# A change to a kernel

A Trainium2 kernel in raw Bass. Each change is traced through the code before it is run; then its result is given, and at the end why.

## The inputs

From the reference program:

~~~python
kernel_name = 'mk_decoder_preln_d2_seqx_r8_40bdb0'
~~~

The reference program's inputs, by name, type and shape:

~~~text
x: float32 [64, 128, 128]
ctx_1024: float32 [64, 120, 128]
mask_1x1xSxS2_ik0: int32 [1, 1, 128, 120]
L0_attn_wq: float32 [128, 128]
L0_attn_bq: float32 [128]
L0_attn_wk: float32 [128, 128]
L0_attn_bk: float32 [128]
L0_attn_wv: float32 [128, 128]
L0_attn_bv: float32 [128]
L0_attn_wp: float32 [128, 128]
L0_attn_bp: float32 [128]
L0_xattn_Wq: float32 [128, 128]
L0_xattn_bq: float32 [128]
L0_xattn_Wk: float32 [128, 128]
L0_xattn_bk: float32 [128]
L0_xattn_Wv: float32 [128, 128]
L0_xattn_bv: float32 [128]
L0_xattn_Wo: float32 [128, 128]
L0_xattn_bo: float32 [128]
L0_ffn_weight: float32 [128, 128]
L1_attn_Wq: float32 [128, 128]
L1_attn_Wk: float32 [128, 128]
L1_attn_Wv: float32 [128, 128]
L1_attn_Wo: float32 [128, 128]
L1_attn_bo: float32 [128]
L1_attn_proj: float32 [16, 32, 8]
L1_xattn_Wq: float32 [128, 128]
L1_xattn_bq: float32 [128]
L1_xattn_Wk: float32 [128, 128]
L1_xattn_bk: float32 [128]
L1_xattn_Wv: float32 [128, 128]
L1_xattn_bv: float32 [128]
L1_xattn_Wo: float32 [128, 128]
L1_xattn_bo: float32 [128]
L1_ffn_gate_w: float32 [64, 128]
L1_ffn_gate_bias: float32 [64]
L1_ffn_Wg: float32 [64, 88, 128]
L1_ffn_Wu: float32 [64, 88, 128]
L1_ffn_Wd: float32 [64, 128, 88]
L1_ffn_Sg: float32 [176, 128]
L1_ffn_Su: float32 [176, 128]
L1_ffn_Sd: float32 [128, 176]
~~~

## The kernel

This version passes the check below. Parts that the changes do not touch are left out, as marked.

~~~python
from contextlib import ExitStack
import concourse.bass as bass
import numpy as np
from concourse import mybir
from concourse.alu_op_type import AluOpType as ALU
ACT = mybir.ActivationFunctionType
F32 = mybir.dt.float32
F32R = mybir.dt.float32r
BF16 = mybir.dt.bfloat16
I32 = mybir.dt.int32
AX = mybir.AxisListType.X
P = 128
NSEQ = 64
SK = 120
# ... lines 15 to 20 stand in the diff
M = 32
E, I, TOPK, NG, TOPG = 64, 88, 8, 8, 4
REGION = NSEQ * P
# ... lines 24 to 28 left out
SCALE = DH ** -0.5
LN_EPS, FAV_EPS = 1e-5, 1e-6
ROUTED = 2.5
GONE = -3.0e38
CONSTS = [("ident", P), ("causal", P), ("causal_t", P), ("upper", P), ("rope_c", 2 * P), ("rope_s", 2 * P),
          ("blocks", H * DA), ("first_slot", E), ("last_tile", E), ("tile_no", TCOLS), ("expert", E), ("before", NG * NG)]
BIASES = [("qkv0", 3 * P), ("o0", P), ("q_x0", P), ("ctx", 4 * P), ("o_x0", P), ("o_f", P), ("q_x1", P), ("o_x1", P),
          ("gate", E)]
WEIGHTS = [("qkv0", 3 * P), ("o0", P), ("q_x0", P), ("ctx", 4 * P), ("o_x0", P), ("ffn", P), ("qkv_f", 3 * P),
           ("proj_f", H * M), ("o_f", P), ("q_x1", P), ("o_x1", P), ("gate", E), ("shared_gu", 4 * I)]
def columns(parts):
    at, n = {}, 0
    for name, w in parts:
        at[name] = (n, n + w)
        n += w
    return at, n
def build(nc, x_d, ctx_d, mask_d, const_d, bias_d, weight_d, wgu_d, wdown_d, sdown_d, out_d,
# ... lines 46 to 49 left out
    with ExitStack() as ctx:
# ... lines 51 to 54 left out
        wide = ctx.enter_context(nc.psum_tensor("wide", [P, 2, 2, 4, P], F32))
        bank = ctx.enter_context(nc.psum_tensor("bank", [P, G, 512], F32))
# ... lines 57 to 71 left out
        causal4 = sb("causal4", [P, 4, P], BF16)
        causal4_t = sb("causal4_t", [P, 4, P], BF16)
        mask_i = sb("mask_i", [P, SK], I32)
        maskb = sb("maskb", [P, SK], BF16)
        mask4 = sb("mask4", [P, 4, SK], BF16)
        mask4_t = sb("mask4_t", [SK, 4, P], BF16)
        seen = sb("seen", [P, SK])
# ... lines 79 to 91 left out
        def sa(name, shape, dt=F32):
            return first.enter_context(nc.sbuf_tensor(name, shape, dt))
        x_in = sa("x_in", [P, G, P])
        ctx_in = sa("ctx_in", [SK, G, P])
        x = sa("x", [P, G, P])
        xb = sa("xb", [P, G, P])
        stats = sa("stats", [P, G, 6])
        mv = sa("mv", [P, G, 2])
        lnv = sa("lnv", [P, G])
        rstd = sa("rstd", [P, G])
# ... lines 102 to 110 stand in the diff
        kt = sa("kt", [P, G, 4, P], F32R)
        v = sa("v", [P, G, H, DA])
        qpad = sa("qpad", [P, G, H, PAD])
        qt = sa("qt", [P, G, 4, P], F32R)
        pt = sa("pt", [P, 2, H, P])
        pt_flat = pt[:, :, :, :].rearrange("p a h c -> p (a h c)")
        phi = pt_flat.rearrange("p (b i c) -> p b i c", b=G, i=2)
# ... lines 118 to 148 stand in the diff
        w_down = sb("w_down", [I, E * P])
        tok = sb("tok", [P, TU, P])
        tok_t = sb("tok_t", [P, 4, P])
# ... lines 152 to 159 left out
        which = sb("which", [P, TCOLS])
# ... lines 161 to 176 left out
        own = sb("own", [P, 2, P])
# ... lines 178 to 181 left out
        s_hid_t = sb("s_hid_t", [I, 2, 2 * P])
        got = sb("got", [P, 2, TOPK, P])
        acc = sb("acc", [P, 2, P])
# ... lines 185 to 191 stand in the diff
        def per_stream(name):
            return [sem(f"{name}_{st}") for st in range(2)]
        loads, setup, setup_pe, mask_t = sem("loads"), sem("setup"), sem("setup_pe"), sem("mask_t")
# ... lines 195 to 198 left out
        dve_own, pool_own = per_stream("dve_own"), per_stream("pool_own")
# ... lines 200 to 208 left out
        def at(it, b=B2 - 1, k=0, K=1):
            return (it * K + k) * B2 + b + 1 + B2
        def before(it, b, k=0, K=1):
            return (it * K + k) * B2 + b + 1
# ... lines 213 to 220 left out
        def plain(eng):
            eng.sem_inc(carried, 1)
# ... lines 223 to 233 left out
        def turns(eng, layer0, layer1):
            def turn(it):
                weave((layer0(0, it), BEATS0), (layer1(1, it - 1), BEATS1))
                weave((layer1(0, it), BEATS1), (layer0(1, it), BEATS0))
# ... lines 238 to 248 left out
        def _(sp):
            def load(st, turn):
                src = bass.ds(turn * G + st * B2, B2)
                dst = slice(st * B2, st * B2 + B2)
                sp.dma_start(x_in[:, dst, :], x_d[src].rearrange("s t f -> t s f")).then_inc(x_loaded[st], 16)
                sp.dma_start(ctx_in[:, dst, :], ctx_d[src].rearrange("s t f -> t s f")).then_inc(c_loaded[st], 16)
            def load_next(st, it):
                sp.wait_ge(S[st]["ln"], at(it, B2 - 1, 0, 6))
                plain(sp)
                sp.wait_ge(S[st]["xb"], at(it, B2 - 1, 0, 4))
                plain(sp)
                sp.wait_ge(S[st]["ctx_t"], at(it))
                plain(sp)
                load(st, it + 1)
            def store(st, it):
                dst = bass.ds(it * G + st * B2, B2)
                src = slice(st * B2, st * B2 + B2)
                sp.wait_ge(S[st]["res"], at(it, B2 - 1, 4, 5))
                plain(sp)
                sp.dma_start(res_d[dst].rearrange("s t f -> t s f"), x[:, src, :]).then_inc(res_out[st], 16)
                sp.wait_ge(S[st]["ln"], at(it, B2 - 1, 5, 6))
                plain(sp)
                sp.dma_start(ln_d[dst].rearrange("s t f -> t s f"), ln_r[:, src, :]).then_inc(ln_out[st], 16)
# ... lines 272 to 279 left out
            sp.wait_ge(setup_pe, 1)
# ... lines 281 to 343 left out
        def _(pe):
            ahead(pe, "pe")
            pe.wait_ge(setup, 1)
            pe.transpose(bank[0:SK, 0, 0:P // 2].bitcast(BF16), maskb[:, :], identb[:, :]).then_inc(mask_t, 1)
            pe.wait_ge(setup, 2)
            def turn(out, in_, n_in):
                return pe.transpose(out, in_, ident[0:n_in, 0:n_in])
            def norm_t(st, it, k, freed, src=ln):
                for b in range(B2):
# ... lines 353 to 355 left out
                    turn(bank[:, q, 0:P], src[:, q, :], P).then_inc(S[st]["lnt_mm"], 1)
            def through(st, it, k, weight, width, name):
                for b in range(B2):
                    q = st * B2 + b
                    pe.wait_ge(S[st]["ln_t"], at(it, b, k, 6))
                    pe.matmul(bank[:, q, 0:width], ln_t[:, q, :], weight, start=True, stop=True).then_inc(S[st][name], 1)
            def keys_t(st, it, k, sk, freed, n_freed):
                for b in range(B2):
                    q = st * B2 + b
                    pe.wait_ge(S[st]["klo"], at(it, b, k, 3))
                    pe.wait_ge(S[st][freed], n_freed(b))
                    for g in range(4):
                        mm = turn(bank[:, q, g * sk:(g + 1) * sk],
                                  kpad[0:sk, q, 4 * g:4 * g + 4, :].rearrange("p h c -> p (h c)"), sk)
                    mm.then_inc(S[st]["kt_mm"], 1)
            def queries_t(st, it, ready, n_ready, free, n_free):
                for b in range(B2):
                    q = st * B2 + b
                    pe.wait_ge(S[st][ready], n_ready(b))
                    pe.wait_ge(S[st][free], n_free(b))
                    for g in range(4):
# ... lines 377 to 383 stand in the diff
                    for half in range(2):
                        if not half:
                            pe.wait_ge(sems["qt"], at(it, b, 2 * a, 6))
                        if b or half:
                            pe.wait_ge(sems["max"], half_at(it, a, b, half) - 1)
                        else:
                            pe.wait_ge(sems["exp"], half_at(it, a, 0, 0) - 1)
                        for c in range(2):
                            if mask is not None:
                                pe.matmul(wide[:, st, c, :, 0:sk], identb[:, :], mask, start=True, stop=False,
                                          skip_group_check=True)
                        for g in range(4):
                            for c in range(2):
                                j = 32 * (2 * half + c)
                                mm = pe.matmul(wide[:, st, c, g, 0:sk], qt[j:j + 3 * DH, q, g, :],
                                               keys[j:j + 3 * DH, q, g, 0:sk], start=mask is None, stop=True,
                                               skip_group_check=True)
                        mm.then_inc(sems["sc_mm"], 1)
# ... lines 402 to 404 left out
                for b in range(B2):
                    q = st * B2 + b
                    for half in range(2):
                        if not half:
                            pe.wait_ge(sems["qt"], at(it, b, 2 * a + 1, 6))
                        if b or half:
                            pe.wait_ge(sems["exp"], half_at(it, a, b, half) - 1)
                        else:
                            pe.wait_ge(sems["max"], half_at(it, a, 1, 1))
                        for c in range(2):
                            if mask_turned is not None:
                                pe.matmul(wide[0:sk, st, c, :, :], identb[0:sk, 0:sk], mask_turned, start=True,
                                          stop=False, skip_group_check=True)
                        for g in range(4):
                            for c in range(2):
                                j = 32 * (2 * half + c)
                                mm = pe.matmul(wide[0:sk, st, c, g, :], keys[j:j + 3 * DH + 1, q, g, 0:sk],
                                               qt[j:j + 3 * DH + 1, q, g, :], start=mask_turned is None, stop=True,
# ... lines 423 to 443 stand in the diff
                sems = S[st]
                if not opening(it):
                    pe.wait_ge(routed[st], 3 * it - 1)
                for b in range(B2):
                    q = st * B2 + b
                    pe.wait_ge(c_loaded[st], 16 * it + 16)
                    turn(bank[:, q, 0:SK], ctx_in[:, q, :], SK).then_inc(sems["ctx_mm0"], 1)
                yield
                for b in range(B2):
                    q = st * B2 + b
                    pe.wait_ge(sems["ctx_t"], at(it, b))
                    pe.matmul(bank[0:SK, q, :], ctx_t[:, q, :], wt("ctx"), start=True, stop=True
                              ).then_inc(sems["ctx_mm"], 1)
                yield
                yield
                norm_t(st, it, 0, ("ckv", 0, 1))
# ... lines 460 to 462 left out
                keys_t(st, it, 0, SK, "qkv", lambda b: at(it, b, 0, 3))
                yield
                yield
                keys_t(st, it, 1, SK, "kt", lambda b: at(it, b, 0, 3))
                yield
                yield
                keys_t(st, it, 2, P, "kt", lambda b: at(it, b, 1, 3))
# ... lines 470 to 476 stand in the diff
                norm_t(st, it, 1, ("res", 0, 5))
                yield
                through(st, it, 1, wt("q_x0"), P, "qkv_mm")
                yield
# ... lines 481 to 487 stand in the diff
                norm_t(st, it, 2, ("res", 1, 5))
                yield
                through(st, it, 2, sign_w[:, :], P, "proj")
                yield
            def layer1(st, it):
                sems = S[st]
# ... lines 494 to 499 left out
                for b in range(B2):
                    q = st * B2 + b
                    pe.wait_ge(sems["fqkv"], at(it, b))
                    for i in range(2):
                        mm = turn(bank[:, q, i * P:(i + 1) * P], qkv[:, q, i * P:(i + 1) * P], P)
                    mm.then_inc(sems["fqkt_mm"], 1)
                yield
                for i in range(2):
                    for b in range(B2):
                        q = st * B2 + b
                        if i:
                            pe.wait_ge(sems["fsub"], at(it, b, 0, 2))
                        else:
                            pe.wait_ge(sems["fqk_t"], at(it, b))
                        pe.matmul(bank[:, q, :], fqk_t[:, q, i * P:(i + 1) * P], wt("proj_f"), start=True, stop=True
                                  ).then_inc(sems["xw"], 1)
                    yield
                yield
                for b in range(B2):
                    q = st * B2 + b
                    pe.wait_ge(sems["fphi"], at(it, b, 0, 2))
                    pe.wait_ge(sems["fsub"], at(it, b, 1, 2))
                    for g in range(4):
                        mm = turn(bank[:, q, g * P:(g + 1) * P], phi[:, q, 0, g * P:(g + 1) * P], P)
                    mm.then_inc(sems["pqt_mm"], 1)
                yield
                for b in range(B2):
                    q = st * B2 + b
                    pe.wait_ge(sems["fphi"], at(it, b, 1, 2))
                    pe.wait_ge(sems["pq_t"], at(it, b))
                    for g in range(4):
                        mm = pe.matmul(bank[:, q, g * 4 * DA:(g + 1) * 4 * DA], phi[:, q, 1, g * P:(g + 1) * P],
                                       v[:, q, 4 * g:4 * g + 4, :].rearrange("p h c -> p (h c)"), start=True, stop=True)
                    mm.then_inc(sems["kv_mm"], 1)
                yield
                for b in range(B2):
                    q = st * B2 + b
                    pe.wait_ge(sems["kvb"], at(it, b))
                    for g in range(4):
                        mm = pe.matmul(bank[:, q, g * 4 * DA:(g + 1) * 4 * DA], pq_t[:, q, g * P:(g + 1) * P],
                                       kvb[:, q, g * 4 * DA:(g + 1) * 4 * DA], start=True, stop=True)
                    mm.then_inc(sems["num_mm"], 1)
# ... lines 542 to 546 left out
                yield
                through(st, it, 4, wt("q_x1"), P, "qkv_mm")
                yield
# ... lines 550 to 556 stand in the diff
                norm_t(st, it, 5, ("res", 4, 5), ln_r)
                yield
                for b in range(B2):
                    pe.wait_ge(sems["ln_t"], at(it, b, 5, 6))
                    mm = pe.matmul(bank[:, st * B2, b * E:(b + 1) * E], ln_t[:, st * B2 + b, :], wt("gate"), start=True,
                                   stop=True)
                mm.then_inc(route_mm[st], 1)
# ... lines 564 to 586 left out
            def experts_turn(it, first, last):
                for u in range(TU):
                    t = it * TU + u
                    if not last:
# ... lines 591 to 593 left out
                        turn(bank8[u % 2][:, 0:P], tok[:, u, :], P).then_inc(xt_mm, 1)
# ... lines 595 to 601 left out
                    if not (first and u < 4) and not (last and u >= 4):
# ... lines 603 to 605 left out
                        turn(bank8[4 + u % 2][0:I, 0:P], hid[:, (u - 4) % 4, :], P).then_inc(ht_mm, 1)
# ... lines 607 to 618 left out
            def shared_turn(it):
                for u in range(2):
# ... lines 621 to 623 left out
                    turn(bank8[u][:, 0:P], own[:, u, :], P).then_inc(xt_mm, 1)
# ... lines 625 to 628 left out
                for u in range(2):
                    pe.wait_ge(h_done, NT + it * 2 + u + 1)
                    for c in range(2):
                        mm = turn(bank8[u][0:I, (1 + c) * P:(2 + c) * P], s_hid[:, u, c * I:(c + 1) * I], P)
                    mm.then_inc(ht_mm, 1)
                for u in range(2):
# ... lines 635 to 637 left out
                    for c in range(2):
                        mm = pe.matmul(bank8[4 + u][:, 0:P], s_hid_t[:, u, c * P:(c + 1) * P],
                                       s_down[:, c * P:(c + 1) * P], start=c == 0, stop=c == 1)
                    mm.then_inc(y_mm, 1)
# ... lines 642 to 645 left out
        def _(act):
# ... lines 647 to 655 left out
            def copies(st, made, n_made, name, out, in_):
                for b in range(B2):
                    act.wait_ge(S[st][made], n_made(b))
                    nc.scalar.copy(out(st * B2 + b), in_(st * B2 + b)).then_inc(S[st][name], 1)
            def norm_t(st, it, k):
                copies(st, "lnt_mm", lambda b: at(it, b, k, 6), "ln_t", lambda q: ln_t[:, q, :], lambda q: bank[:, q, 0:P])
            def keys_t(st, it, k, out, sk):
                copies(st, "kt_mm", lambda b: at(it, b, k, 3), "kt", lambda q: out[:, q, :, :],
                       lambda q: bank[:, q, 0:4 * sk].rearrange("p (g c) -> p g c", g=4))
            def queries_t(st, it, k):
                copies(st, "qt_mm", lambda b: at(it, b, k, 6), "qt", lambda q: qt[:, q, :, :],
                       lambda q: bank[:, q, :].rearrange("p (g c) -> p g c", g=4))
            def high_parts(dst, src, sk, step):
                out = dst[0:sk, :, 0:2 * step].rearrange("p h (c e) -> p h c e", c=2)[:, :, :, 0:DH].bitcast(F32R)
                heads = src.rearrange("p (h a c) -> p h a c", h=H, a=1)
                return nc.scalar.copy(out, heads.to_broadcast((sk, H, 2, DH)))
            def attention(st, it, a, sk):
                for _ in range(4):
                    yield
                queries_t(st, it, 2 * a + 1)
                yield
                for b in range(B2):
                    for half in range(2):
                        act.wait_ge(S[st]["st_mm"], half_made(it, a, b, half))
                        if not half:
                            act.wait_ge(S[st]["pv"], at(it, b, a, 3) - 1)
                        nc.scalar.activation(pt[0:sk, st, 8 * half:8 * half + 8, :],
                                             wide[0:sk, st, :, :, :].rearrange("p j g c -> p (j g) c"), ACT.Exp
                                             ).then_inc(S[st]["exp"], 1)
# ... lines 685 to 692 stand in the diff
                yield
                yield
                norm_t(st, it, k)
                yield
            def cross_queries(st, it, k):
                yield
                for b in range(B2):
                    act.wait_ge(S[st]["qkv"], at(it, b, k, 3))
                    high_parts(qpad[:, st * B2 + b, :, :], qkv[:, st * B2 + b, 0:P], P, 16).then_inc(S[st]["qhi"], 1)
# ... lines 702 to 704 left out
            def layer0(st, it):
                copies(st, "ctx_mm0", lambda b: at(it, b), "ctx_t", lambda q: ctx_t[:, q, :], lambda q: bank[:, q, 0:SK])
# ... lines 707 to 709 left out
                for b in range(B2):
                    act.wait_ge(S[st]["ckv"], at(it, b))
                    high_parts(kpad[:, st * B2 + b, :, :], ckv[:, st * B2 + b, 0, :], SK, DH).then_inc(S[st]["khi"], 1)
# ... lines 713 to 716 left out
                keys_t(st, it, 0, kt_x[0], SK)
                yield
                for b in range(B2):
                    high_parts(kpad[:, st * B2 + b, :, :], ckv[:, st * B2 + b, 2, :], SK, DH).then_inc(S[st]["khi"], 1)
                yield
                keys_t(st, it, 1, kt_x[1], SK)
                yield
                for b in range(B2):
                    q = st * B2 + b
                    act.wait_ge(S[st]["rope"], at(it, b))
                    high_parts(kpad[:, q, :, :], qkv[:, q, P:2 * P], P, DH).then_inc(S[st]["khi"], 1)
                    high_parts(qpad[:, q, :, :], qkv[:, q, 0:P], P, 16).then_inc(S[st]["qhi"], 1)
# ... lines 729 to 741 left out
            def layer1(st, it):
# ... lines 743 to 754 left out
                for i in range(2):
                    for b in range(B2):
                        q = st * B2 + b
                        act.wait_ge(S[st]["fsub"], at(it, b, i, 2))
                        nc.scalar.activation(phi[:, q, i, :], phi[:, q, i, :], ACT.Exp).then_inc(S[st]["fexp"], 1)
# ... lines 760 to 778 left out
            def experts_turn(it, first, last):
                for u in range(TU):
# ... lines 781 to 790 left out
                    if not (first and u < 6) and not (last and u >= 6):
# ... lines 792 to 815 left out
                shared_turn(it)
        @block.gpsimd
        def _(pool):
# ... lines 819 to 824 stand in the diff
            nc.gpsimd.memset(total[:, :], 0.0)
            nc.gpsimd.memset(ones_e[:, :], 1.0)
            nc.gpsimd.memset(idx_all[:, :], 0)
# ... lines 828 to 839 stand in the diff
                    if k:
                        pool.wait_ge(S[st]["res"], at(it, b, {1: 0, 2: 2, 3: 3}[k], 5))
                    else:
                        pool.wait_ge(S[st]["res"], before(it, b, 0, 5))
                        pool.wait_ge(x_loaded[st], 16 * it + 16)
                    nc.gpsimd.tensor_tensor(xb[:, q, :], src[:, q, :], bias(name), ALU.add).then_inc(S[st]["xb"], 1)
            def low_part(dst, src, sk, place, hi_place=0):
                return nc.gpsimd.tensor_tensor(dst[0:sk, :, place:place + DH].bitcast(F32R),
                                               src.rearrange("p (h c) -> p h c", h=H), dst[0:sk, :, 0:DH], ALU.subtract)
            def values_x(st, it, i, ready):
                for b in range(B2):
# ... lines 851 to 857 stand in the diff
                    pool.wait_ge(S[st]["khi"], at(it, b, i, 3))
                    low_part(kpad[:, q, :, :], ckv[:, q, 2 * i, :], SK, 2 * DH).then_inc(S[st]["klo"], 1)
            def send(st, turn, n):
                q, j = st * B2 + n // TOPK, n % TOPK
                if n == 0:
                    pool.wait_ge(routed[st], 3 * turn + 3)
                    plain(pool)
                    if isinstance(turn, int) and turn == 0:
# ... lines 866 to 869 left out
            def attention(st, it, sends):
                for _ in range(11):
                    if sends and sends[0] < B2 * TOPK:
                        send(st, it - 1, sends[0])
                        sends[0] += 1
                    yield
# ... lines 876 to 881 left out
            def cross_queries(st, it, k):
                yield
                for b in range(B2):
                    q = st * B2 + b
# ... lines 886 to 891 stand in the diff
                with_bias(st, it, 0, "o0", x_in)
                yield
                yield
# ... lines 895 to 899 left out
                for b in range(B2):
                    q = st * B2 + b
                    own = it * (B2 * ROPE) + b * ROPE
                    pool.wait_ge(S[st]["qkv"], at(it, b, 0, 3))
                    qk = qkv[:, q, 0:2 * P].rearrange("p (n c) -> p n c", c=2)
                    sin = const("rope_s").rearrange("p (n c) -> p n c", c=2)
                    crossed = rot[:, 1, :].rearrange("p (n c) -> p n c", c=2)
                    nc.gpsimd.tensor_tensor(rot[:, 0, :], qkv[:, q, 0:2 * P], const("rope_c"), ALU.mult)
                    nc.gpsimd.tensor_tensor(crossed[:, :, 0], qk[:, :, 1], sin[:, :, 0], ALU.mult
# ... lines 909 to 916 stand in the diff
                    pool.wait_ge(S[st]["rope"], at(it, b))
                yield
                values_x(st, it, 1, None)
# ... lines 920 to 922 left out
                for b in range(B2):
                    q = st * B2 + b
                    pool.wait_ge(S[st]["khi"], at(it, b, 2, 3))
                    low_part(kpad[:, q, :, :], qkv[:, q, P:2 * P], P, 2 * DH).then_inc(S[st]["klo"], 1)
                    pool.wait_ge(S[st]["qhi"], at(it, b, 0, 3))
                    low_part(qpad[:, q, :, :], qkv[:, q, 0:P], P, DH).then_inc(S[st]["qlo"], 1)
                yield
                yield
# ... lines 931 to 941 stand in the diff
            def layer1(st, it):
                yield from norm(st, it, 2, "o_f")
                yield
                for b in range(B2):
                    q = st * B2 + b
                    pool.wait_ge(S[st]["fqkv"], at(it, b))
                    nc.gpsimd.tensor_tensor(sq[:, q, :], qkv[:, q, 0:2 * P], qkv[:, q, 0:2 * P], ALU.mult
                                            ).then_inc(S[st]["sq"], 1)
                for _ in range(9):
                    yield
# ... lines 952 to 958 stand in the diff
                for n in range(B2 * TOPK):
                    send(st, TURNS - 1, n)
            def store_tiles(it, half):
# ... lines 962 to 971 left out
            def gather(it):
                for u in range(2):
                    if not opening(it):
                        pool.wait_ge(summed, it * 2 + u - 1)
                        plain(pool)
                    nc.gpsimd.tensor_copy(idx_f[:, u, :], row_all[:, bass.ds(it * 16 + u * 8, 8)]).then_inc(picked, 1)
                    pool.wait_ge(picked, it * 2 + u + 1)
                    plain(pool)
# ... lines 980 to 988 left out
        def _(dve):
            ahead(dve, "dve")
            dve.wait_ge(loads, 16 * N_LOADS)
            dve.wait_ge(setup_pe, 1)
# ... lines 993 to 1008 left out
            nc.vector.tensor_scalar(q_bias1[:, :], bias("q_x1"), SCALE, None, ALU.mult).then_inc(dve_step, 1)
# ... lines 1010 to 1016 left out
            class Chain:
                def __init__(self, st, it, start):
                    self.sem, self.base, self.n = dve_own[st], it * (STEPS0 + STEPS1) + start, 0
                def __call__(self, ins, alone=False):
                    self.n += 1
                    ins.then_inc(self.sem, 1)
# ... lines 1023 to 1025 left out
                def note(self, ins):
                    self.n += 1
                    ins.then_inc(self.sem, 1)
            def statistics(own, st, it, k, src):
                for b in range(B2):
# ... lines 1031 to 1035 left out
                    ins = nc.vector.bn_stats(stats[:, q, :], src[:, q, :])
                    if b < B2 - 1:
                        own.note(ins)
                own(ins, alone=True)
# ... lines 1040 to 1042 left out
            def normalise(st, it, k, src, out):
# ... lines 1044 to 1048 left out
                for b in range(B2):
                    q = st * B2 + b
                    nc.vector.tensor_scalar(out[:, q, :], src[:, q, :], mv[:, q, 0:1], rstd[:, q:q + 1], ALU.subtract,
                                            ALU.mult).then_inc(S[st]["ln"], 1)
            def norm(own, st, it, k, src, out):
                statistics(own, st, it, k, src)
                yield
# ... lines 1056 to 1070 stand in the diff
            def attention(own, st, it, a, sk):
                for b in range(B2):
                    for half in range(2):
                        dve.wait_ge(S[st]["sc_mm"], half_made(it, a, b, half))
                        place = qpad[:, st * B2 + b, :, 3 * DH].rearrange("p (g j) -> p j g", j=4)
                        nc.vector.tensor_reduce(place[:, 2 * half:2 * half + 2, :].bitcast(F32R),
                                                wide[:, st, :, :, 0:sk], AX, ALU.max, negate=True
                                                ).then_inc(S[st]["max"], 1)
                        yield
                yield
# ... lines 1081 to 1090 stand in the diff
                for b in range(B2):
                    q = st * B2 + b
                    dve.wait_ge(S[st]["proj"], at(it, b, k, 5))
# ... lines 1094 to 1097 left out
                    else:
                        base = xb
                        dve.wait_ge(S[st]["xb"], at(it, b, n_xb, 4))
                    nc.vector.tensor_tensor(x[:, q, :], base[:, q, :], bank[:, q, 0:P], ALU.add
                                            ).then_inc(S[st]["res"], 1)
            def cross_queries(st, it, k, n_raw, scale, bias_tile):
                for b in range(B2):
                    q = st * B2 + b
                    dve.wait_ge(S[st]["qkv_mm"], at(it, b, k, 4))
                    nc.vector.scalar_tensor_tensor(qkv[:, q, 0:P], bank[:, q, 0:P], scale, bias_tile, ALU.mult, ALU.add
                                                   ).then_inc(S[st]["qkv"], 1)
# ... lines 1109 to 1111 left out
            def layer0(st, it):
# ... lines 1113 to 1115 left out
                for b in range(B2):
                    q = st * B2 + b
                    dve.wait_ge(S[st]["ctx_mm"], at(it, b))
                    nc.vector.tensor_tensor(ckv[:, q, :, :].rearrange("p a c -> p (a c)"), bank[0:SK, q, :],
                                            bias("ctx")[0:SK, :], ALU.add).then_inc(S[st]["ckv"], 1)
# ... lines 1121 to 1124 left out
                for b in range(B2):
                    q = st * B2 + b
                    dve.wait_ge(S[st]["qkv_mm"], at(it, b, 0, 4))
                    nc.vector.tensor_tensor(qkv[:, q, :], bank[:, q, 0:3 * P], bias("qkv0"), ALU.add
                                            ).then_inc(S[st]["qkv"], 1)
# ... lines 1130 to 1141 left out
            def layer1(st, it):
# ... lines 1143 to 1145 left out
                for b in range(B2):
                    q = st * B2 + b
                    dve.wait_ge(S[st]["sq"], at(it, b))
                    nc.vector.tensor_reduce(norm2[:, q, :], sq[:, q, :].rearrange("p (h c) -> p h c", c=DH), AX, ALU.add
                                            ).then_inc(S[st]["norm2"], 1)
                yield
                for i in range(2):
                    for b in range(B2):
                        q = st * B2 + b
                        dve.wait_ge(S[st]["xw"], at(it, b, i, 2))
                        feats = bank[:, q, :].rearrange("p (h m) -> p h m", h=H)
                        cut = fmax[:, q, i * H:(i + 1) * H]
                        own(nc.vector.tensor_reduce(cut, feats, AX, ALU.max))
                        dve.wait_ge(S[st]["norm2"], at(it, b))
                        own(nc.vector.scalar_tensor_tensor(cut, norm2[:, q, i * H:(i + 1) * H], 0.5, cut, ALU.mult,
                                                           ALU.add))
                        nc.vector.tensor_tensor(phi[:, q, i, :].rearrange("p (h m) -> p h m", h=H), feats,
                                                cut.rearrange("p (h a) -> p h a", a=1).to_broadcast((P, H, M)),
                                                ALU.subtract).then_inc(S[st]["fsub"], 1)
                    yield
                for i in range(2):
                    for b in range(B2):
                        q = st * B2 + b
                        dve.wait_ge(S[st]["fexp"], at(it, b, i, 2))
                        nc.vector.tensor_scalar(phi[:, q, i, :], phi[:, q, i, :], FAV_EPS, None, ALU.add
                                                ).then_inc(S[st]["fphi"], 1)
                    yield
                for b in range(B2):
                    q = st * B2 + b
                    dve.wait_ge(S[st]["kv_mm"], at(it, b))
                    nc.vector.tensor_tensor(kvb[:, q, :], bank[:, q, 0:H * DA], const("blocks"), ALU.mult
# ... lines 1177 to 1183 stand in the diff
                yield from cross_queries(st, it, 3, 1, SCALE, q_bias1[:, :])
                yield from attention(own, st, it, 2, SK)
                yield from project(st, it, 4, 3)
# ... lines 1187 to 1189 left out
            def router(own, st, it):
# ... lines 1191 to 1193 left out
                own(nc.vector.tensor_scalar(sc[:, two, :], sc[:, two, :], 1.0, None, ALU.add))
                own(nc.vector.reciprocal(sc[:, two, :], sc[:, two, :]))
                for q in seqs:
                    ins = nc.vector.tensor_tensor(sfc[:, q, :], sc[:, q, :], bias("gate"), ALU.add)
                own(ins, alone=True)
                for q in seqs:
                    for g in range(NG):
                        ins = nc.vector.max(top8[:, q, g, :], sfc[:, q, g * 8:(g + 1) * 8])
                own(ins)
                own(nc.vector.tensor_tensor(gsum[:, two, :], top8[:, two, :, 0], top8[:, two, :, 1], ALU.add))
                yield
                for q in seqs:
                    mine = gsum[:, q, :].rearrange("p (g a) -> p g a", a=1).to_broadcast((P, NG, NG))
                    theirs = gsum[:, q, :].rearrange("p (a g) -> p a g", a=1).to_broadcast((P, NG, NG))
                    nc.vector.tensor_tensor(more[:, q, :, :], theirs, mine, ALU.is_gt)
                    ins = nc.vector.tensor_tensor(least[:, q, :, :], theirs, mine, ALU.is_ge)
                own(ins)
                for q in seqs:
                    ins = nc.vector.tensor_tensor(least[:, q, :, :].rearrange("p a g -> p (a g)"),
                                                  least[:, q, :, :].rearrange("p a g -> p (a g)"), const("before"),
# ... lines 1214 to 1226 left out
                for q in seqs:
                    ins = nc.vector.max(best[:, q, :], masked[:, q, :])
                own(ins, alone=True)
                for q in seqs:
                    ins = nc.vector.match_replace(taken[:, q, :], best[:, q, :], masked[:, q, :], GONE)
# ... lines 1232 to 1246 left out
                for q in seqs:
                    b = q - st * B2
                    ins = nc.vector.tensor_tensor(slot[:, q, :], bank[:, st * B2 + 1, b * E:(b + 1) * E],
# ... lines 1250 to 1256 left out
                for q in seqs:
                    ins = nc.vector.max(slot8[:, q, :], slot[:, q, :])
                own(ins)
                own(nc.vector.tensor_scalar(idx[:, two, :], slot8[:, two, :], -1.0, None, ALU.add))
                for q in seqs:
                    for j in range(TOPK):
                        ins = nc.vector.scalar_tensor_tensor(picks_of[st][:, j, :], slot[:, q, :], slot8[:, q, j:j + 1],
# ... lines 1264 to 1274 left out
            def late(ins):
                nonlocal done
                done += 1
                ins.then_inc(dve_step, 1)
# ... lines 1279 to 1286 left out
            nc.vector.tensor_scalar(tail_i[:, :], tail_f[:, :], spare[:, 0:1], None, ALU.add).then_inc(tables, 1)
# ... lines 1288 to 1312 left out
            def moves(it):
                def own(ins, n):
                    ins.then_inc(moving, 1)
                    dve.wait_ge(moving, it * 5 + n)
# ... lines 1317 to 1323 left out
                nc.vector.tensor_reduce(moved[:, :], same[:, :, :], AX, ALU.add).then_inc(moving, 1)
            def experts_turn(it, first, last):
                for u in range(TU):
                    t = it * TU + u
                    if not (first and u < 2) and not (last and u >= 2):
# ... lines 1329 to 1331 left out
                        nc.vector.tensor_tensor(hid[:, (u - 2) % 4, :], act_g[:, (u - 2) % 4, :],
                                                bank8[2 + u % 2][:, I:2 * I], ALU.mult).then_inc(h_done, 1)
# ... lines 1334 to 1338 left out
                    if not last and u == 5:
                        dve.wait_ge(moving, it * 5 + 4)
                        seq = bass.ds(it * 8, 8)
                        nc.vector.tensor_tensor(row_all[:, seq], moved[:, :], idx_all[:, seq], ALU.add
# ... lines 1343 to 1348 left out
            def sums(it):
                for u in range(2):
                    dve.wait_ge(g_act, NT + it * 2 + u + 1)
                    nc.vector.tensor_tensor(s_hid[:, u, :], s_act[:, u, :], bank8[2 + u][:, 2 * I:4 * I], ALU.mult
                                            ).then_inc(h_done, 1)
                for u in range(2):
# ... lines 1355 to 1359 left out
                    nc.vector.tensor_tensor(acc[:, u, :], res[:, u, :], bank8[4 + u][:, 0:P], ALU.add
                                            ).then_inc(acc_step, 1)
                    dve.wait_ge(gathered[u], 16 * TOPK * (it + 1))
                    for j in range(TOPK):
                        dve.wait_ge(acc_step, t * TOPK + j + 1)
                        ins = nc.vector.scalar_tensor_tensor(
                            acc[:, u, :], got[:, u, j, :], w_all[:, bass.ds(it * 16 + u * 8 + j, 1)], acc[:, u, :],
                            ALU.mult, ALU.add)
                        ins.then_inc(acc_step if j < TOPK - 1 else summed, 1)
# ... lines 1369 to 1375 stand in the diff
    c = np.zeros((P, n), np.float32)
    def put(name, value):
        c[:, at[name][0]:at[name][1]] = value
# ... lines 1379 to 1383 left out
    theta = 1.0 / 10000.0 ** (2.0 * np.arange(DH // 2, dtype=np.float32) / DH)
    ang = (i[:, None].astype(np.float32) * theta[None, :].astype(np.float32)).astype(np.float32)
    cos = np.repeat(np.cos(ang)[:, None, :, None], 2, 3).reshape(P, 1, DH)
    sin = np.stack([-np.sin(ang), np.sin(ang)], -1).reshape(P, 1, DH)
    both = np.repeat(np.array([SCALE, 1.0]), H)[None, :, None]
    put("rope_c", (both * cos).reshape(P, -1))
    put("rope_s", (both * sin).reshape(P, -1))
    put("blocks", np.tile(np.repeat(i[:, None] // M == np.arange(4)[None, :], DA, 1), (1, 4)))
# ... lines 1392 to 1395 left out
    g = np.arange(NG)
    put("before", (g[None, :] < g[:, None]).reshape(1, -1))
# ... lines 1398 to 1431 left out
~~~

## The check

Each version is built for the chip and then run in the instruction-level simulator with its race detector on. The run must end, and the outputs must be finite and agree with the reference within bounds. A version can fail by a data race, a semaphore race, a deadlock, NaN or inf, wrong values, a read of memory that it has not written, or a refusal by the build. The simulator fills memory that was never written with NaN and refuses most reads of bytes that still belong to an earlier tile.

## Change 1, to the kernel above

~~~diff
--- before.py
+++ after.py
@@ -15,6 +15,7 @@
 H, DH = 16, 8
 DA = DH + 1
 PAD = 32
+VW = 8 * DH
 G = 4
 B2 = 2
 TURNS = NSEQ // G
@@ -102,9 +103,12 @@
         ln = sa("ln", [P, G, P])
         ln_r = sa("ln_r", [P, G, P])
         ln_t = sa("ln_t", [P, G, P])
-        ctx_t = sa("ctx_t", [P, G, SK])
+        ctx_t = ln_t[:, :, 0:SK]
         kt_x = [sa(f"kt_x{i}", [P, G, 4, SK], F32R) for i in range(2)]
-        v_x = [sa(f"v_x{i}", [SK, G, H, DA]) for i in range(2)]
+        v_x = [sa(f"v_x{i}", [SK, G, P]) for i in range(2)]
+        v_pad = sa("v_pad", [P, G, H * VW + 3 * DH])
+        rden_t = sa("rden_t", [P, 2, 4 * P])
+        kvb = rden_t[:, :, :].rearrange("p s (b c) -> p (s b) c", b=2)[:, :, 0:H * DA]
         qkv = sa("qkv", [P, G, 3 * P])
         rot = sa("rot", [P, 2, 2 * P])
         kpad = sa("kpad", [P, G, H, PAD])
@@ -118,31 +122,27 @@
         ckv = phi[0:SK, :, 0, :].rearrange("p b (a c) -> p b a c", a=4)
         pq_t = phi[:, :, 0, :]
         fqk_t = phi[:, :, 1, 0:2 * P]
+        sq = phi[:, :, 0, 0:2 * P]
+        o = phi[:, :, 1, 0:P]
+        top8 = phi[:, :, 0, 0:E].rearrange("p b (g c) -> p b g c", c=8)
+        taken, gw, slot = (phi[:, :, 0, i * E:(i + 1) * E] for i in range(1, 4))
         rden = sa("rden", [P, G, H])
-        o = sa("o", [P, G, P])
         o_t = sa("o_t", [P, G, P])
-        sq = sa("sq", [P, G, 2 * P])
         norm2 = sa("norm2", [P, G, 2 * H])
         fmax = sa("fmax", [P, G, 2 * H])
-        kvb = sa("kvb", [P, G, H * DA])
         sc = sa("sc", [P, G, E])
         sfc = sa("sfc", [P, G, E])
-        top8 = sa("top8", [P, G, NG, 8])
         gsum = sa("gsum", [P, G, NG])
         more = sa("more", [P, G, NG, NG])
         least = sa("least", [P, G, NG, NG])
         glead = sa("glead", [P, G, NG])
         masked = sa("masked", [P, G, E])
         best = sa("best", [P, G, 8])
-        taken = sa("taken", [P, G, E])
         chosen = sa("chosen", [P, G, E])
         chosenb = sa("chosenb", [P, G, E], BF16)
-        gw = sa("gw", [P, G, E])
         wsum = sa("wsum", [P, G])
-        slot = sa("slot", [P, G, E])
         slot8 = sa("slot8", [P, G, 8])
-        picks_of = [sq[:, 2 * st:2 * st + 2, :].rearrange("p b c -> p (b c)").rearrange("p (j e) -> p j e", j=8)
-                    for st in range(2)]
+        picks_of = [phi[:, B2 * st, 1, :].rearrange("p (j e) -> p j e", j=8) for st in range(2)]
         w8 = sa("w8", [P, G, 8])
         idx = sa("idx", [P, G, 8], I32)
         first.close()
@@ -185,7 +185,7 @@
         names = {
             "dve": "mv ln ckv qkv max o res norm2 fsub fphi kvb",
             "act": "ctx_t khi qhi kt ln_t qt exp o_t fqkv fqk_t fexp pq_t",
-            "pool": "xb rope klo qlo sq",
+            "pool": "xb rope values klo qlo sq",
             "pe": "ctx_mm0 ctx_mm kt_mm lnt_mm qkv_mm qt_mm sc_mm st_mm pv ot_mm proj fqkt_mm xw kv_mm pqt_mm num_mm",
         }
         S = [{n: sem(f"{n}_{st}") for part in names.values() for n in part.split()} for st in range(2)]
@@ -377,7 +377,7 @@
                         mm = turn(bank[:, q, g * P:(g + 1) * P],
                                   qpad[:, q, 4 * g:4 * g + 4, :].rearrange("p h c -> p (h c)"), P)
                     mm.then_inc(S[st]["qt_mm"], 1)
-            def attention(st, it, a, keys, values, sk, mask, mask_turned):
+            def attention(st, it, a, keys, sk, mask, mask_turned):
                 sems = S[st]
                 for b in range(B2):
                     q = st * B2 + b
@@ -423,21 +423,29 @@
                                                skip_group_check=True)
                         mm.then_inc(sems["st_mm"], 1)
                         yield
+                    pe.wait_ge(sems["values"], at(it, b, a, 3))
                     pe.wait_ge(sems["exp"], half_at(it, a, b, 1))
-                    for h in range(H):
-                        mm = pe.matmul(bank[:, q, h * DA:(h + 1) * DA], pt[0:sk, st, 4 * (h % 4) + h // 4, :],
-                                       values[:, q, h, :], start=True, stop=True)
+                    for g in range(4):
+                        for j in range(4):
+                            at_head = VW * (4 * g + j) + (3 - j) * DH
+                            mm = pe.matmul(bank[0:2 * 4 * DH, q, g * P:(g + 1) * P],
+                                           v_pad[0:sk, q, at_head:at_head + 2 * 4 * DH], pt[0:sk, st, 4 * j + g, :],
+                                           start=j == 0, stop=j == 3)
                     mm.then_inc(sems["pv"], 1)
                     yield
             def project(st, it, k, weight):
-                for b in range(B2):
-                    q = st * B2 + b
-                    pe.wait_ge(S[st]["o"], at(it, b, k, 4))
-                    turn(bank[:, q, 0:P], o[:, q, :], P).then_inc(S[st]["ot_mm"], 1)
-                yield
-                for b in range(B2):
-                    q = st * B2 + b
-                    pe.wait_ge(S[st]["o_t"], at(it, b, k, 4))
+                if k == 2:
+                    for b in range(B2):
+                        q = st * B2 + b
+                        pe.wait_ge(S[st]["o"], at(it, b, k, 4))
+                        turn(bank[:, q, 0:P], o[:, q, :], P).then_inc(S[st]["ot_mm"], 1)
+                    yield
+                for b in range(B2):
+                    q = st * B2 + b
+                    if k == 2:
+                        pe.wait_ge(S[st]["o_t"], at(it, b))
+                    else:
+                        pe.wait_ge(S[st]["o"], at(it, b, k, 4))
                     pe.matmul(bank[:, q, 0:P], o_t[:, q, :], weight, start=True, stop=True).then_inc(S[st]["proj"], 1)
                 yield
             def layer0(st, it):
@@ -470,7 +478,7 @@
                 yield
                 queries_t(st, it, "qlo", lambda b: at(it, b, 0, 3), "kt", lambda b: at(it, b, 2, 3))
                 yield
-                yield from attention(st, it, 0, kt, v, P, causal4[:, :, :], causal4_t[:, :, :])
+                yield from attention(st, it, 0, kt, P, causal4[:, :, :], causal4_t[:, :, :])
                 yield from project(st, it, 0, wt("o0"))
                 yield
                 yield
@@ -481,7 +489,7 @@
                 yield
                 queries_t(st, it, "qlo", lambda b: at(it, b, 1, 3), "qkv", lambda b: at(it, b, 1, 3))
                 yield
-                yield from attention(st, it, 1, kt_x[0], v_x[0], SK, mask4[:, :, :], mask4_t[:, :, :])
+                yield from attention(st, it, 1, kt_x[0], SK, mask4[:, :, :], mask4_t[:, :, :])
                 yield from project(st, it, 1, wt("o_x0"))
                 yield
                 yield
@@ -550,7 +558,7 @@
                 yield
                 queries_t(st, it, "qlo", lambda b: at(it, b, 2, 3), "qkv", lambda b: at(it, b, 2, 3))
                 yield
-                yield from attention(st, it, 2, kt_x[1], v_x[1], SK, None, None)
+                yield from attention(st, it, 2, kt_x[1], SK, None, None)
                 yield from project(st, it, 3, wt("o_x1"))
                 yield
                 yield
@@ -685,8 +693,9 @@
                         yield
                     yield
             def project(st, it, k):
-                copies(st, "ot_mm", lambda b: at(it, b, k, 4), "o_t", lambda q: o_t[:, q, :], lambda q: bank[:, q, 0:P])
-                yield
+                if k == 2:
+                    copies(st, "ot_mm", lambda b: at(it, b), "o_t", lambda q: o_t[:, q, :], lambda q: bank[:, q, 0:P])
+                    yield
                 yield
             def norm(st, it, k):
                 rstd_of(st, it, k)
@@ -819,6 +828,7 @@
             ahead(pool, "pool")
             for t in [qpad, kpad]:
                 nc.gpsimd.memset(t[:, :, :, :], 0.0)
+            nc.gpsimd.memset(v_pad[:, :, :], 0.0)
             nc.gpsimd.memset(zeros[:, :], 0.0)
             nc.gpsimd.memset(onesb[:, :], 1.0)
             nc.gpsimd.memset(totalb[:, :], 0.0)
@@ -828,12 +838,13 @@
             nc.gpsimd.memset(eps[:, :], LN_EPS).then_inc(pool_step, 1)
             pool.wait_ge(pool_step, 1)
             nc.gpsimd.memset(kpad[:, :, :, 3 * DH:3 * DH + 1], 1.0)
-            for t in [v] + v_x:
-                last = nc.gpsimd.memset(t[:, :, :, DH:DH + 1], 1.0)
-            last.then_inc(setup_pe, 1)
+            for q in range(G):
+                heads = v_pad[:, q, 0:H * VW].rearrange("p (h c) -> p h c", c=VW)
+                nc.gpsimd.memset(heads[:, :, VW - DH:VW], 1.0)
+            nc.gpsimd.memset(v[:, :, :, DH:DH + 1], 1.0).then_inc(setup_pe, 1)
             pool.wait_ge(setup, 2)
             pool.wait_ge(loads, 16 * N_LOADS)
-            ROPE = 3
+            ROPE = 2
             def with_bias(st, it, k, name, src):
                 for b in range(B2):
                     q = st * B2 + b
@@ -851,7 +862,14 @@
                     q = st * B2 + b
                     pool.wait_ge(S[st]["ckv"], at(it, b))
                     plain(pool)
-                    nc.gpsimd.tensor_copy(v_x[i][:, q, :, 0:DH], ckv[:, q, 2 * i + 1, :].rearrange("p (h c) -> p h c", h=H))
+                    nc.gpsimd.tensor_copy(v_x[i][:, q, :], ckv[:, q, 2 * i + 1, :])
+            def values(st, it, a, b, src, sk):
+                q = st * B2 + b
+                pool.wait_ge(S[st]["pv"], before(it, b, a, 3))
+                plain(pool)
+                heads = v_pad[0:sk, q, 0:H * VW].rearrange("p (h c) -> p h c", c=VW)
+                nc.gpsimd.tensor_copy(heads[:, :, 3 * DH:4 * DH], src.rearrange("p (h c) -> p h c", h=H)
+                                      ).then_inc(S[st]["values"], 1)
             def keys_low(st, it, i):
                 for b in range(B2):
                     q = st * B2 + b
@@ -886,6 +904,8 @@
                     pool.wait_ge(S[st]["qhi"], at(it, b, k, 3))
                     low_part(qpad[:, q, :, :], qkv[:, q, 0:P], P, DH).then_inc(S[st]["qlo"], 1)
                 yield
+                for b in range(B2):
+                    values(st, it, k, b, v_x[k - 1][:, st * B2 + b, :], SK)
                 yield
             def layer0(st, it):
                 sends = None if opening(it) else [0]
@@ -909,8 +929,7 @@
                                             ).then_inc(pool_own[st], 1)
                     nc.gpsimd.tensor_tensor(crossed[:, :, 1], qk[:, :, 0], sin[:, :, 1], ALU.mult
                                             ).then_inc(pool_own[st], 1)
-                    nc.gpsimd.tensor_copy(v[:, q, :, 0:DH], qkv[:, q, 2 * P:3 * P].rearrange("p (h c) -> p h c", h=H)
-                                          ).then_inc(pool_own[st], 1)
+                    values(st, it, 0, b, qkv[:, q, 2 * P:3 * P], P)
                     pool.wait_ge(pool_own[st], own + ROPE)
                     nc.gpsimd.tensor_tensor(qkv[:, q, 0:2 * P], rot[:, 0, :], rot[:, 1, :], ALU.add
                                             ).then_inc(S[st]["rope"], 1)
@@ -931,11 +950,9 @@
                 yield
                 yield from attention(st, it, sends)
                 yield
-                yield
                 yield from norm(st, it, 1, "o_x0")
                 yield from cross_queries(st, it, 1)
                 yield from attention(st, it, sends)
-                yield
                 yield
                 yield from norm(st, it)
                 yield
@@ -952,7 +969,7 @@
                 yield from norm(st, it, 3, "o_x1")
                 yield from cross_queries(st, it, 2)
                 yield from attention(st, it, None)
-                for _ in range(10):
+                for _ in range(9):
                     yield
             turns(pool, layer0, layer1)
             for st in range(2):
@@ -1056,15 +1073,21 @@
                 normalise(st, it, k, src, out)
                 yield
                 yield
-            def heads_out(own, st, it, b, made, n_made):
+            def heads_out_t(own, st, it, a, b):
                 q = st * B2 + b
-                dve.wait_ge(S[st][made], n_made)
+                dve.wait_ge(S[st]["pv"], at(it, b, a, 3))
+                own(nc.vector.reciprocal(rden_t[0:4 * DH, st, :], bank[4 * DH:8 * DH, q, :]))
+                for g in range(4):
+                    ins = nc.vector.tensor_tensor(o_t[4 * DH * g:4 * DH * (g + 1), q, :],
+                                                  bank[0:4 * DH, q, g * P:(g + 1) * P],
+                                                  rden_t[0:4 * DH, st, g * P:(g + 1) * P], ALU.mult)
+                ins.then_inc(S[st]["o"], 1)
+            def heads_out(own, st, it, b):
+                q = st * B2 + b
+                dve.wait_ge(S[st]["num_mm"], at(it, b))
                 heads = bank[:, q, 0:H * DA].rearrange("p (h c) -> p h c", h=H)
-                if made == "num_mm":
-                    own(nc.vector.tensor_scalar(rden[:, q, :], heads[:, :, DH], M * FAV_EPS, None, ALU.add))
-                    own(nc.vector.reciprocal(rden[:, q, :], rden[:, q, :]))
-                else:
-                    own(nc.vector.reciprocal(rden[:, q, :], heads[:, :, DH]))
+                own(nc.vector.tensor_scalar(rden[:, q, :], heads[:, :, DH], M * FAV_EPS, None, ALU.add))
+                own(nc.vector.reciprocal(rden[:, q, :], rden[:, q, :]))
                 nc.vector.tensor_tensor(o[:, q, :].rearrange("p (h c) -> p h c", h=H), heads[:, :, 0:DH],
                                         rden[:, q, :].rearrange("p (h a) -> p h a", a=1).to_broadcast((P, H, DH)),
                                         ALU.mult).then_inc(S[st]["o"], 1)
@@ -1081,10 +1104,11 @@
                 for b in range(B2):
                     yield
                     yield
-                    heads_out(own, st, it, b, "pv", at(it, b, a, 3))
+                    heads_out_t(own, st, it, a, b)
                     yield
             def project(st, it, k, n_xb):
-                yield
+                if k == 3:
+                    yield
                 residual(st, it, k, n_xb)
                 yield
             def residual(st, it, k, n_xb):
@@ -1177,7 +1201,7 @@
                                             ).then_inc(S[st]["kvb"], 1)
                 yield
                 for b in range(B2):
-                    heads_out(own, st, it, b, "num_mm", at(it, b))
+                    heads_out(own, st, it, b)
                 yield
                 yield from project(st, it, 3, 2)
                 yield from norm(own, st, it, 4, x, ln)
@@ -1369,7 +1393,7 @@
             sums(0)
             with dve.Fori(1, NSEQ // 2) as it:
                 sums(it)
-BEATS0, BEATS1 = 47, 40
+BEATS0, BEATS1 = 45, 39
 STEPS0, STEPS1 = 10, 49
 def shape_tables():
     at, n = columns(CONSTS)
~~~

### Trace

1. Hunks in order.
 - `VW = 64` is added.
 - `ctx_t` becomes a view of `ln_t`. `v_x` becomes flat [SK, G, P]. `v_pad` and `rden_t` are new, and `kvb` is a view of `rden_t`.
 - `sq`, `o`, `top8`, `taken`, `gw`, `slot` and `picks_of` become views of `phi`, hence of `pt`.
 - Semaphore `values` is added, one per stream.
 - PE `attention` now forms a transposed product from `v_pad` and `pt`. `project` transposes only for k == 2.
 - ACT `project` loses the copy and one yield for k other than 2.
 - Pool zeroes `v_pad`, sets its ones, and gains `values()`. `ROPE` goes from 3 to 2 and yields are dropped.
 - DVE gains `heads_out_t`, and `project` yields extra only for k == 3.
 - `BEATS0, BEATS1` become 45, 39.

2. `v_pad` geometry. Head h occupies columns 64h to 64h+63, with values at 24..31 and ones at 56..63. The window is `VW * (4 * g + j) + (3 - j) * DH`, 64 wide.
 - j=0: it starts at 24, so values land on rows 0..7 and ones on rows 32..39. It runs to 64h+88, covering columns 0..23 of the next head, which are zero.
 - j=1: it starts at 16, giving rows 8..15 and 40..47.
 - j=3: it starts at 0, giving rows 24..31 and 56..63.
 - Last head: h=15 has j=3 and ends at 1024, inside 1048.

 Rows therefore do not mix heads. The weights slice `4 * j + g` equals the former `4 * (h % 4) + h // 4` with h = 4g+j.

3. PSUM bits. Four groups share one bank, each with `start=j == 0`. The Trainium skill's PSUM page says the first matmul's flag clears bits, not data, over the bank in the quadrants written. Does group g=1 damage g=0? Group g=0 has issued j=0..3 before g=1 starts, and columns are disjoint, so finished sums stay. All 512 columns of rows 0..63 are written.

4. `heads_out_t`. `reciprocal(rden_t[0:32, st, :], bank[32:64, q, :])` shifts one quadrant, 32 partitions each side. The product reads bank rows 0..31 and `rden_t` rows 0..31 and writes `o_t` rows 32g..32g+31; row 32g+8j+d is feature 8h+d. There is one PSUM tensor input, and starts are 0, 32, 64, 96. `o_t` is thus [feature, token], the lhsT that `project` needs. The `own` count stays one per sequence, matching unchanged `STEPS0` and `STEPS1`.

5. `rden_t[:, st, :]` is shared by b=0 and b=1. Can b=1's reciprocal overwrite it before b=0's products read it? Both run on VectorE, a strict FIFO; its next op does not start until the pipe empties, according to the Trainium skill's VectorE page. Its stale-data warning is about read after write, and that edge (reciprocal to product) goes through `own`. This is write after read, with no semaphore of its own; queue order carries it.

6. `kvb` view: sequence q lies at `rden_t[:, q//2, 256*(q%2)]`, 144 wide, so streams stay apart. PE reads it for `num_mm`; DVE `heads_out` waits `num_mm` for both b before attention 2 writes `rden_t`. The next `kvb` write is DVE's own, after its own products.

7. `values` counts. `before(it, b, a, 3)` is (3it+a)*2+b+1; the sems start two ahead.
 - First trip (it=0, a=0): the wait is for 1 and 2, met at once. The memset was ordered by `pool.wait_ge(pool_step, 1)`.
 - it=0, a=1: it waits 3 and 4, the counts after attention 0's `pv`.
 - Last layer-1 call: a=2 waits on attention 1.

 PE waits `at(it, b, a, 3)` = 2 higher, so the matching copy has completed before its read. For attentions 1 and 2 Pool emits it in `cross_queries` after `qlo`, whose PE use also precedes the `values` wait, and for attention 0 in `layer0`, before `qlo`; no cycle appears.

8. Pool reading its own `v_x` needs ordering, as neither `values_x` nor its reader has a direct wait between them. `values_x` precedes later Pool `klo` increments; PE consumes `klo` in `keys_t`, and the chain PE to DVE `qkv` to ACT `qhi` returns to Pool before `values`. Some lines between are left out, but the printed waits give the path. The same partitions are read and written.

9. `ROPE = 2`: the removed `v` copy was the third increment, and two `crossed` increments remain. `own = it * 4 + b * 2`, so waits are own+2. This agrees. `v` is still used in layer 1, whose writer is not printed; its ones column is still memset.

10. `ctx_t` in `ln_t`. ACT writes it after `ctx_mm0`, which PE issues after the previous gate product, and matmuls complete in order. PE reads it for `ctx_mm`, then issues `lnt_mm`, after which ACT overwrites with `ln_t`. Closed.

11. `phi` views.
 - `sq` fills phi[q, 0, 0:256] after `fqkv`, later than PE's attention 1 reads. DVE reduces it, and `fsub` waits `norm2` before overwriting. `fqk_t` lies in index 1, apart.
 - `o` fills phi[q, 1, 0:128] after `num_mm`, so after `kv_mm` read phi index 1. PE transposes it before attention 2's `st_mm`, which gates `exp`.
 - Router views occupy 0..255 of index 0 without overlap, and `picks_of` is 8*64 = 512 of index 1. Printed users are all DVE, and the next `ckv` writer is DVE too. The router's call site is left out.

12. Removed `o_t` copy: PE now waits `o` at k of 4. The k == 2 path waits `at(it, b)`, one `o_t` increment per turn. DVE's favour projection is k == 3 in its five-step numbering, so its extra yield matches PE and ACT k == 2.

13. Beats. PE, ACT and DVE each lose two yields in layer 0 and one in layer 1. Pool drops two `yield` lines and 10 to 9. Thus 47-2 = 45 and 40-1 = 39.

14. Space. `v_pad` adds 16768 and `rden_t` 4096; about 14976 bytes leave. Growth is near 5.8 KiB; the total cannot be formed from the printed lines.

15. Weighing: no printed line yields a fault. The riskiest new access is Pool overwriting `v_pad` under PE, closed by `pool.wait_ge(S[st]["pv"], before(it, b, a, 3))`. Residual doubt lies in the unprinted router lines, the space total and the `rden_t` reuse. The forecast is a pass.

Verdict before the run: it passes the check (chance of passing: 80 in 100).

### Result

The version failed with a data race.

~~~text
RaceCondition: Single-core race (core 0)
WRITE(rden_t) without proper synchronization with prior op READ(rden_t) which is DVE instruction #43, but this WRITE is only synchronized with DVE instructions through #42.
Prior Instruction I-8442 : DVE TensorTensor wait:S[dve_own_0]>=3 out=[dt.float32@o_t_set:[[512, 32], [1, 128]]] in=[dt.float32@bank_set:[[2048, 32], [1, 128]], dt.float32@rden_t_set:[[1024, 32], [1, 128]]] op=AluOpType.mult 
Current Instruction I-8447 : DVE Reciprocal wait:S[pv_0]>=4 out=[dt.float32@rden_t_set:[[1024, 32], [1, 512]]] in=[dt.float32@bank_set+66048:[[2048, 32], [1, 512]]]  update:S[dve_own_0]++1
~~~

## Trying a fix

The WRITE is I-8447, the reciprocal for b=1 of stream 0: `bank_set+66048` is partition 32, sequence 1, and `pv_0`>=4 is at(0, 1, 0, 3). The READ, DVE #43, is I-8442, the g=0 product for b=0. The change's `rden_t[0:4 * DH, st, :]` has no b index, so both sequences share bytes. `own` waits only for the b=0 reciprocal, hence "through #42"; the products increment only `o`, and the reciprocal does not wait for that. Step 5 saw this edge but trusted queue order, which the check does not accept. A repair that keeps the shared slot must order b=1's reciprocal after b=0's last product. Waiting for `o` adds no increment or storage; a slot per b would enlarge `rden_t`. Attention a is `o` turn 0, 1 or 3, thus a + a // 2. The `proj` and `num_mm` waits order the other printed reuses of `rden_t`.

~~~diff
--- before.py
+++ after.py
@@ -1076,4 +1076,5 @@
             def heads_out_t(own, st, it, a, b):
                 q = st * B2 + b
+                dve.wait_ge(S[st]["o"], at(it, b, a + a // 2, 4) - 1)
                 dve.wait_ge(S[st]["pv"], at(it, b, a, 3))
                 own(nc.vector.reciprocal(rden_t[0:4 * DH, st, :], bank[4 * DH:8 * DH, q, :]))
~~~

For b=1 the wait needs the `o` increment on b=0's last product, which covers all four reads of `rden_t`. For b=0 it needs only the preceding sequence's count, 2 at the start, where the semaphore already stands. Every counted increment is earlier DVE work, so no cycle arises, and `STEPS0`, `STEPS1` and space are unchanged. The remaining risk is a later fault that this early stop hid, likely in the `phi` views through left-out router lines. A pass is more likely than not. Chance of passing: 82 in 100.

The patched version passed the check.

The run confirms that waiting for the preceding `o` satisfies the race detector; the patched version was not run on a chip. The patch cures the reported pair and keeps the shared `rden_t` slot. The wait for b=0 adds no needed order, since PE's earlier `project` already waited for that `o` count. No other printed place needs mending.

## Why change 1 failed

The message shows the rule: issue order on VectorE's queue does not count as synchronization for a write after a read, so a rewrite needs a wait that covers the last read. Before the change, `rden[:, q, :]` gave each sequence its own slot.

On a chip only the checker objects, by the Trainium skill's VectorE model (not a vendor rule): an instruction whose SBUF output starts in another quadrant than the last is held until all earlier Vector instructions finish. The g=1 product starts at partition 32 after g=0 at 0, so #43 is done before it starts.

The trace in hindsight. Step 5 assumed that the race detector accepts VectorE's FIFO for a write after a read, which no printed line grants. It also quoted the next op's wait for an empty pipe without the same page's remark that an op not held starts earlier. The code showed the gap: PE's `pv` for b=1 waits on no `o` of b=0 in the printed lines.

Step 6 repeated the slip: "DVE's own, after its own products" is no wait. There the order comes from PE, whose `project` waits for `o` before it reaches the `kv_mm` that DVE awaits. Step 11 leans on the same reason for the router views, "the next `ckv` writer is DVE too", and names no wait. The patched version passed with no new wait at either place, so both conclusions held, but that reason alone does not carry them. Step 15's "no printed line yields a fault" rested on step 5 and was false.

To carry over. When a scratch buffer is reused, as when a slot per sequence becomes one slot per stream, find for each rewrite a semaphore wait that can pass only once the last read has completed, directly or by way of another engine's waits. Do so even when reader and writer share the VectorE queue, because this race detector does not accept that queue's order for a write after a read.
